# A change to a kernel

A Trainium2 kernel in raw Bass. Each change is traced through the code before it is run; then its result is given, and at the end why.

## The inputs

From the reference program:

~~~python
kernel_name = 'mk_conv_seq_d2_conv_nhwc192_r4_365d18'
~~~

The reference program's inputs, by name, type and shape:

~~~text
x: float32 [32, 56, 56, 48]
L0_conv_norm1_w: float32 [48]
L0_conv_norm1_b: float32 [48]
L0_conv_qkv_w: float32 [48, 144]
L0_conv_qkv_b: float32 [144]
L0_conv_proj_w: float32 [48, 48]
L0_conv_proj_b: float32 [48]
L0_conv_rpb_table: float32 [169, 6]
L0_conv_norm2_w: float32 [48]
L0_conv_norm2_b: float32 [48]
L0_conv_fc1_w: float32 [48, 192]
L0_conv_fc1_b: float32 [192]
L0_conv_fc2_w: float32 [192, 48]
L0_conv_fc2_b: float32 [48]
L1_conv_ln1_g: float32 [48]
L1_conv_ln1_b: float32 [48]
L1_conv_ln2_g: float32 [48]
L1_conv_ln2_b: float32 [48]
L1_conv_w_qkv_w: float32 [48, 144]
L1_conv_w_qkv_b: float32 [144]
L1_conv_w_proj_w: float32 [48, 48]
L1_conv_w_proj_b: float32 [48]
L1_conv_w_rel: float32 [169, 6]
L1_conv_s_qkv_w: float32 [48, 144]
L1_conv_s_qkv_b: float32 [144]
L1_conv_s_proj_w: float32 [48, 48]
L1_conv_s_proj_b: float32 [48]
L1_conv_s_rel: float32 [169, 6]
L1_conv_mlp_w1: float32 [48, 192]
L1_conv_mlp_b1: float32 [192]
L1_conv_mlp_w2: float32 [192, 48]
L1_conv_mlp_b2: float32 [48]
L1_conv_rel_index: int32 [49, 49]
~~~

## The kernel

This version passes the check below. Parts that the changes do not touch are left out, as marked.

~~~python
from contextlib import ExitStack
import numpy as np
import concourse.bass as bass
from concourse import mybir
B, H, W, C = 32, 56, 56, 48
HEADS, WIN, SHIFT = 6, 7, 3
D = C // HEADS
N = WIN * WIN
HID = 4 * C
REL = (2 * WIN - 1) ** 2
EPS = 1e-5
HI = 64
R = HI + C
M2 = HI + N
PAIRS = B // 2
G = H // WIN
STEPS = PAIRS * G
TOK = WIN * W
P = W // WIN
HN = HEADS * N
IMG = H * W
TP, TK = 98, 4
NPH = 3
UN = 8
XB = 8
HP = HEADS // 2
VC = HP * C
class Step:
    def __init__(self, u, c, t=0):
        self.u, self.c, self.t = u, c, t
    def val(self, scale, add):
        return self.u * (UN * scale) + (self.c * scale + add)
    def uses(self, of):
        return self.u * (UN // of) + self.c // of
    def last(self):
        return isinstance(self.u, int) and self.t == NPH - 1 and UN * self.u + self.c == STEPS - 1
    def next(self):
        if isinstance(self.u, int) and UN * self.u + self.c == STEPS - 1:
            return Step(0, 0, self.t + 1)
        return Step(self.u, self.c + 1, self.t)
    def before(self, n):
        return isinstance(self.u, int) and self.t == 0 and UN * self.u + self.c < n
    def mod(self, of):
        return self.c % of
def build(nc, A, out):
    fp32, i32, fp32r = mybir.dt.float32, mybir.dt.int32, mybir.dt.float32r
    ALU, ACT, AX = mybir.AluOpType, mybir.ActivationFunctionType, mybir.AxisListType
    ctx = ExitStack()
    with ctx:
        def sb(name, shape, dt=fp32):
            return ctx.enter_context(nc.sbuf_tensor(name, shape, dt))
        def sem(name):
            return ctx.enter_context(nc.semaphore(name))
# ... lines 54 to 57 left out
        PH = [
# ... lines 59 to 64 left out
            dict(mlp1, wqkv=L1 + "s_qkv_w", bqkv=L1 + "s_qkv_b", wp=L1 + "s_proj_w",
                 bp=L1 + "s_proj_b", table=L1 + "s_rel", shift=SHIFT, neg=-1e9),
        ]
        assert len(PH) == NPH
        scratch = [nc.dram_tensor(f"xT{k}", (PAIRS, R, IMG), fp32, kind="Internal").ap()
                   for k in range(NPH + 1)]
# ... lines 71 to 76 left out
        ones = sb("ones", [R, R])
        headmask = sb("headmask", [R, HEADS])
        eps = sb("eps", [R, 1])
        kcol = sb("kcol", [128, 2])
        regions = sb("regions", [M2, 3, N])
        wq = sb("wq", [R, NPH, R])
        wk = sb("wk", [R, NPH, R])
# ... lines 84 to 90 left out
        center_hi = sb("center_hi", [R, R], fp32r)
        w2 = sb("w2", [128, NPH, 3, R])
        GA1, BE1, GA2, BE2, BQ, BK, BV, BP, B2 = range(9)
        cols = sb("cols", [R, NPH, 9])
        b1c = sb("b1c", [128, NPH, 3])
        bias = sb("bias", [M2, NPH, 4, HN])
        Qbd = sb("Qbd", [R, 2, P, 128])
        V2 = sb("V2", [M2, 4, 2 * P, VC])
        E = sb("E", [M2, 2, P, HEADS, HI])
        oT = sb("oT", [R, P, N])
        with ExitStack() as early:
            def tmp(name, shape, dt=fp32):
                return early.enter_context(nc.sbuf_tensor(name, shape, dt))
# ... lines 104 to 109 left out
            oh_hi = tmp("oh_hi", [128, N * N])
            tab = tmp("tab", [128, NPH, 2, HEADS])
            neg = tmp("neg", [M2, NPH, 3, N])
        xin = sb("xin", [R, XB, TOK])
        x_hi, x_lo = sb("x_hi", [R, TOK], fp32r), sb("x_lo", [R, TOK], fp32r)
        x1_hi, x1_lo = sb("x1_hi", [R, TOK], fp32r), sb("x1_lo", [R, TOK], fp32r)
        xn1_hi, xn1_lo = sb("xn1_hi", [R, TOK], fp32r), sb("xn1_lo", [R, TOK], fp32r)
        xn2_hi, xn2_lo = sb("xn2_hi", [R, TOK], fp32r), sb("xn2_lo", [R, TOK], fp32r)
        sq1 = sb("sq1", [R, TOK])
        va1 = sb("va1", [R, TOK])
        rs1 = sb("rs1", [R, TOK])
        xn1 = sb("xn1", [R, P, WIN, WIN])
        KT = sb("KT", [R, P, N])
        Kbd = sb("Kbd", [R, 2, P, HEADS, N])
        S = sb("S", [M2, P, HEADS, N])
        mx = sb("mx", [M2, P * HEADS])
        sm = sb("sm", [M2, P * HEADS])
        rs = sb("rs", [M2, 2, P * HEADS])
        ET = sb("ET", [M2, 2, HP, M2])
        x1 = sb("x1", [R, 2, WIN, W])
        sq2 = sb("sq2", [R, TOK])
        va2 = sb("va2", [R, TOK])
        rs2 = sb("rs2", [R, TOK])
        xn2 = sb("xn2", [R, TOK])
        hT = sb("hT", [128, 3, TOK])
        xout = sb("xout", [R, 2, TOK])
        bank = [ctx.enter_context(nc.psum_tensor(f"bank{k}", [128, 512], fp32)) for k in range(8)]
        pS, pT, pO0, pO1, pA0, pA1, pD0, pD1 = bank
        pO = [pO0, pO1]
        def strided(ap, dims):
            return bass.AP(ap.tensor, ap.offset, [list(ap.ap[0])] + [list(d) for d in dims])
        zeroed = sem("zeroed")
        const_in = sem("const_in")
        par_in = sem("par_in")
        idx_in = sem("idx_in")
        onehot = sem("onehot")
        tab_mm = sem("tab_mm")
        set_up = sem("set_up")
        bias_mm = sem("bias_mm")
        fold = sem("fold")
        tm_in = [sem(f"tm_in{b}") for b in range(4)]
        tz_done, tr_done, cm_done = sem("tz_done"), sem("tr_done"), sem("cm_done")
        cm_out = [sem(f"cm_out{b}") for b in range(4)]
        cm_in = [sem(f"cm_in{b}") for b in range(4)]
        tr2_done, to_done = sem("tr2_done"), sem("to_done")
        to_out = [sem(f"to_out{b}") for b in range(4)]
        xin_in = [sem(f"xin_in{b}") for b in range(XB)]
# ... lines 157 to 161 left out
        kbd_done, v_done = sem("kbd_done"), sem("v_done")
        s_mm, s_done = sem("s_mm"), sem("s_done")
        mx_done, sub_done, exp_done, sum_done, rcp_done, norm_done = (
            sem(n) for n in ("mx_done", "sub_done", "exp_done", "sum_done", "rcp_done", "norm_done"))
        tr_mm, et_done = sem("tr_mm"), sem("et_done")
        pv_mm = sem("pv_mm")
        oT_done, oT1_done = sem("oT_done"), sem("oT1_done")
        proj_mm, x1_done, ctr2_mm, sq2_done, var2_mm, va2_done, rs2_done, xn2_done = (
# ... lines 170 to 173 left out
        x_lo_done, xn1_lo_done, x1_lo_done, xn2_lo_done = (
            sem(n + "_lo_done") for n in ("x", "xn1", "x1", "xn2"))
        fc1_mm, gelu_done = sem("fc1_mm"), sem("gelu_done")
        fc2_mm, x2_done = sem("fc2_mm"), sem("x2_done")
        def col(t, j, v, o=0):
            return [(cols[r:r + C, t, j:j + 1], v[o:o + C].rearrange("(c a) -> c a", a=1)) for r in (0, HI)]
        def diag(tile, t, src):
            return [(tile[r:r + C, t, r:r + C], src) for r in (0, HI)]
        par = []
        for t, ph in enumerate(PH):
            wqkv, bqkv = A[ph["wqkv"]], A[ph["bqkv"]]
            for k, tile in enumerate((wq, wk, wvr)):
                par += diag(tile, t, wqkv[:, k * C:(k + 1) * C])
            par += diag(wp, t, A[ph["wp"]])
            for j, v, o in ((GA1, ph["g1"], 0), (BE1, ph["b1"], 0), (GA2, ph["g2"], 0), (BE2, ph["b2"], 0),
                            (BQ, ph["bqkv"], 0), (BK, ph["bqkv"], C), (BV, ph["bqkv"], 2 * C),
                            (BP, ph["bp"], 0), (B2, ph["c2"], 0)):
                par += col(t, j, A[v], o)
            for k, lo, r, h0, n in ((0, 0, 0, 0, 128), (1, 0, 0, 128, 64), (1, 64, HI, 0, 64), (2, 0, HI, 64, 128)):
                par.append((w1[r:r + C, t, k, lo:lo + n], A[ph["w1"]][:, h0:h0 + n]))
                par.append((w2[lo:lo + n, t, k, r:r + C], A[ph["w2"]][h0:h0 + n, :]))
                par.append((b1c[lo:lo + n, t, k:k + 1], A[ph["c1"]][h0:h0 + n].rearrange("(c a) -> c a", a=1)))
            par.append((tab[:, t, 0, :], A[ph["table"]][0:128, :]))
# ... lines 197 to 200 left out
        TABLES = [("rel_const", [0]), (L1 + "rel_index", [1, 2])]
        CLEARED = [tz, wq, wk, wvr, wp, w1, w2, cols, b1c, tab, bias, neg, Qbd, V2, E, oT]
        def flat(tile):
            ap = tile[:]
            n = 1
            for d in ap.shape[1:]:
                n *= d
            return strided(ap, [[1, n]])
# ... lines 209 to 213 left out
            def peeled(i):
                iteration(*(Step(0, (i + k) % STEPS, (i + k) // STEPS) if 0 <= i + k < NPH * STEPS else None
                            for k in ahead))
# ... lines 217 to 224 left out
        SPLIT = WIN - SHIFT
        def piece(k, j, part):
            s = PH[j.t]["shift"]
            pair, g = j.val(1, 0) // G, j.val(1, 0) % G
            if part == 0:
                return scratch[k][bass.ds(pair, 1), :, bass.ds(g * TOK + s * W, SPLIT * W)]\
                    .rearrange("a r n -> (a r) n")
            if s:
                g, at = (j.val(1, 1)) % G, 0
            else:
                at = SPLIT * W
            return scratch[k][bass.ds(pair, 1), :, bass.ds(g * TOK + at, SHIFT * W)]\
                .rearrange("a r n -> (a r) n")
        def of_step(dram, j):
            pair, g = j.val(1, 0) // G, j.val(1, 0) % G
            return dram[bass.ds(pair, 1), bass.ds(g, 1)].rearrange("a b p i e -> (a b p) i e")
        def mine(part):
            return slice(0, SPLIT * W) if part == 0 else slice(SPLIT * W, TOK)
        def gv(j, scale=1, add=0):
            return j.val(scale, add + j.t * STEPS * scale)
        @block.sync
# ... lines 246 to 248 left out
            def load_x(j):
                b = j.mod(4)
                if not j.before(4):
                    sp.wait_ge(tz_done, j.val(1, -3))
                sp.dma_start(tm[:, b], of_step(x_tm, j))\
                  .then_inc(tm_in[b], 16)
            for c in range(4):
                load_x(Step(0, c))
            def load_index(k):
                index = A[TABLES[k][0]]
                if len(index.shape) == 2:
                    index = index.rearrange("a b -> (a b)")
                sp.dma_start(idx_i[:, :], index.rearrange("(a n) -> a n", a=1).to_broadcast([128, N * N]))\
                  .then_inc(idx_in, 16)
# ... lines 263 to 273 left out
            def load(j):
                b = j.mod(XB)
                if not j.before(XB):
                    sp.wait_ge(x1_done, gv(j, 1, 1 - XB))
                if j.t:
                    done = (j.val(1, 0) // G) * G + (G + (j.t - 1) * STEPS)
                    for k in range(2):
                        sp.wait_ge(out_st[k], done * 16)
                for part in range(2):
                    sp.dma_start(xin[:, b, mine(part)], piece(j.t, j, part)).then_inc(xin_in[b], 16)
            def store(j):
                t = j.t
                b = j.mod(2)
                sp.wait_ge(x2_done, gv(j, 1, 1))
                for part in range(2):
                    sp.dma_start(piece(j.t + 1, j, part), xout[:, b, mine(part)]).then_inc(out_st[b], 16)
            load(Step(0, 0))
            load(Step(0, 1))
            def iteration(a, b, c, d, e):
                if a and not a.last() and not a.next().last():
                    load(a.next().next())
                if e:
                    store(e)
# ... lines 297 to 299 left out
            def load_cm(j):
                b = j.mod(4)
                if not j.before(4):
                    sp.wait_ge(tr2_done, j.val(1, -3))
                sp.dma_start(cm[:, b], scratch[NPH][bass.ds(j.val(1, 0) // G, 1), :, bass.ds((j.val(1, 0) % G) * TOK, TOK)]
                             .rearrange("a r n -> (a r) n")).then_inc(cm_in[b], 16)
# ... lines 306 to 311 left out
        def _(pool):
# ... lines 313 to 315 left out
            def store_cm(j):
                b = j.mod(4)
                pool.wait_ge(cm_done, j.val(1, 1))
                pool.dma_start(scratch[0][bass.ds(j.val(1, 0) // G, 1), :, bass.ds((j.val(1, 0) % G) * TOK, TOK)]
                               .rearrange("a r n -> (a r) n"), cm[:, b]).then_inc(cm_out[b], 16)
# ... lines 321 to 325 left out
            def norm(j, q):
                b = j.mod(2)
                pool.wait_ge(rcp_done, gv(j, 4, q + 1))
                e = strided(E[:, b, 2 * q, 0, 0:1], [[HI, 2 * HEADS], [1, N]])
                r = strided(rs[:, b, 2 * HEADS * q:2 * HEADS * q + 1], [[1, 2 * HEADS], [0, N]])
                pool.tensor_tensor(e, e, r, ALU.mult).then_inc(norm_done, 1)
            def spread_k(j, half):
                if half == 0:
                    pool.wait_ge(kT_done, gv(j, 1, 1))
                p0 = half * P // 2
                k = strided(KT[:, p0, 0:1], [[N, P // 2], [0, HEADS], [1, N]])
                m = strided(headmask[:, 0:1], [[0, P // 2], [1, HEADS], [0, N]])
                pool.tensor_tensor(Kbd[:, j.mod(2), p0:p0 + P // 2], k, m, ALU.mult).then_inc(kbd_done, 1)
            def low(j, x, hi, lo, hi_done, done):
                pool.wait_ge(hi_done, gv(j, 1, 1))
                pool.tensor_tensor(lo[:, :], x, hi[:, :].bitcast(fp32), ALU.subtract).then_inc(done, 1)
            def iteration(a, b, c, d, e):
                if a:
                    low(a, xin[:, a.mod(XB)], x_hi, x_lo, x_hi_done, x_lo_done)
                if c:
                    norm(c, 2)
                    norm(c, 3)
                if b:
                    norm(b, 0)
                if a:
                    spread_k(a, 0)
                if b:
                    norm(b, 1)
                if d:
                    low(d, x1[:, d.mod(2)].rearrange("p r c -> p (r c)"), x1_hi, x1_lo, x1_hi_done, x1_lo_done)
                if a:
                    spread_k(a, 1)
            sweep(pool, iteration)
        @block.scalar
        def _(act):
            act.wait_ge(zeroed, len(CLEARED) + 1)
            for to, of in par:
                act.dma_start(to, of).then_inc(par_in, 16)
            act.preload_act_table_set("natural_log_exp_and_others")
            def evac_et(j, p):
                act.wait_ge(tr_mm, gv(j, P, p + 1))
                act.activation(flat3(ET[:, p % 2]), pT[0:M2, 0:HP * M2], ACT.Copy).then_inc(et_done, 1)
            def flat3(ap):
                return strided(ap, [[1, HP * M2]])
            def evac_o(j):
                act.wait_ge(pv_mm, gv(j, P, P))
                act.activation(strided(oT[0:C, 0, 0:1], [[1, TOK]]), pO0[0:C, 0:TOK],
                               ACT.Identity, bias=cols[0:C, j.t, BV:BV + 1]).then_inc(oT_done, 1)
            def square(j, mm, src, dst, done):
                act.wait_ge(mm, gv(j, 1, 1))
                act.activation(dst[:, :], src[0:R, 0:TOK], ACT.Square).then_inc(done, 1)
            def inverse_std(j, mm, src, va, rstd, va_done, done):
                act.wait_ge(mm, gv(j, 1, 1))
                act.activation(va[:, :], src[0:R, 0:TOK], ACT.Ln, bias=eps[:, 0:1], scale=1.0 / C ** 3).then_inc(va_done, 1)
                act.wait_ge(va_done, gv(j, 1, 1))
                act.activation(rstd[:, :], va[:, :], ACT.Exp, scale=-0.5).then_inc(done, 1)
            def exps(j, q):
                act.wait_ge(sub_done, gv(j, 4, q + 1))
                e = strided(E[:, j.mod(2), 2 * q, 0, 0:1], [[HI, 2 * HEADS], [1, N]])
                s = strided(S[:, 2 * q, 0, 0:1], [[N, 2 * HEADS], [1, N]])
                act.activation(e, s, ACT.Exp).then_inc(exp_done, 1)
            def evac_k(j):
                t = j.t
                act.wait_ge(k_mm, gv(j, 1, 1))
                act.activation(flat(KT), pA0[0:R, 0:TOK], ACT.Identity, bias=cols[:, t, BK:BK + 1]).then_inc(kT_done, 1)
            def evac_q(j):
                t = j.t
                act.wait_ge(q_mm, gv(j, 1, 1))
                for r in (0, HI):
                    src = pA1[r:r + C, 0:TOK].rearrange("p (a n) -> p a n", n=N)
                    ins = act.activation(Qbd[r:r + C, j.mod(2), :, r:r + N], src, ACT.Identity,
                                         bias=cols[r:r + C, t, BQ:BQ + 1])
                ins.then_inc(q_done, 1)
            def evac_v(j, half):
                act.wait_ge(v_mm, gv(j, 2, half + 1))
                src_bank = (pA1, pA0)[half]
                for odd in range(2):
                    src = strided(src_bank[0:N, odd * D:odd * D + 1], [[C, P], [2 * D, HP], [1, D]])
                    dst = strided(V2[HI * odd:HI * odd + N, j.mod(4), half * P, odd * D:odd * D + 1],
                                  [[VC, P], [C + 2 * D, HP], [1, D]])
                    ins = act.activation(dst, src, ACT.Copy)
                ins.then_inc(v_done, 1)
            def hidden(j, k):
                t, gelu = j.t, PH[j.t]["gelu"]
                act.wait_ge(fc1_mm, gv(j, 3, k + 1))
                act.activation(hT[:, k], (pD0, pD1, pD0)[k][:, 0:TOK], gelu, bias=b1c[:, t, k:k + 1])\
                   .then_inc(gelu_done, 1)
            def iteration(a, b, c, d, e):
                for p in range(P):
                    if c:
                        evac_et(c, p)
                    if p == 0:
                        if e:
                            square(e, ctr2_mm, pD1, sq2, sq2_done)
                        if d:
                            evac_o(d)
                        if c:
                            exps(c, 3)
                    if p == 1:
                        if a:
                            square(a, ctr1_mm, pA0, sq1, sq1_done)
                        if e:
                            inverse_std(e, var2_mm, pD0, va2, rs2, va2_done, rs2_done)
                    if p == 2:
                        if b:
                            exps(b, 0)
                        if a:
                            inverse_std(a, var1_mm, pA1, va1, rs1, va1_done, rs1_done)
                    if p == 3:
                        if e:
                            hidden(e, 0)
                            hidden(e, 1)
                    if p == 4:
                        if e:
                            hidden(e, 2)
                            act.preload_act_table_set("natural_log_exp_and_others")
                        if b:
                            exps(b, 1)
                    if p == 5:
                        if a:
                            evac_k(a)
                            evac_q(a)
                    if p == 6:
                        if b:
                            exps(b, 2)
                    if p == 7:
                        if a:
                            evac_v(a, 0)
                            evac_v(a, 1)
            sweep(act, iteration)
            def store_tm(j):
                b = j.mod(4)
                act.wait_ge(to_done, j.val(1, 1))
                act.dma_start(of_step(o_tm, j), tm[:, b])\
                   .then_inc(to_out[b], 16)
            for c in range(UN):
                store_tm(Step(0, c))
            with act.Fori(1, STEPS // UN) as u:
                for c in range(UN):
                    store_tm(Step(u, c))
            for b in range(4):
                act.wait_ge(to_out[b], 16 * STEPS // 4)
        @block.vector
        def _(dve):
            chained = [0]
            def chain(ins):
                chained[0] += 1
                ins.then_inc(fold, 1)
                dve.wait_ge(fold, chained[0])
            def spread_x(j):
                b = j.mod(4)
                dve.wait_ge(tm_in[b], 16 * j.uses(4) + 16)
                if not j.before(4):
                    dve.wait_ge(tr_done, j.val(1, -3))
                src = strided(tm[:, b, 0, 0:1], [[C, TK], [TK * C, 2], [1, C]])
                dst = strided(tz[:, b, 0, 0:1], [[128, TK], [HI, 2], [1, C]])
                dve.tensor_copy(dst, src).then_inc(tz_done, 1)
            def evac_cm(j):
                b = j.mod(4)
                dve.wait_ge(tr_done, j.val(1, 1))
                if not j.before(4):
                    dve.wait_ge(cm_out[b], j.uses(4) * 16)
                src = strided(bank[j.mod(2)][0:R, 0:1], [[1, TP], [TP, TK]])
                dve.tensor_copy(strided(cm[:, b, 0:1], [[TK, TP], [1, TK]]), src).then_inc(cm_done, 1)
            dve.wait_ge(zeroed, 1)
# ... lines 491 to 500 left out
            dve.wait_ge(const_in, 16 * len(consts))
            for t, ph in enumerate(PH):
                for r in (0, HI):
                    chain(dve.tensor_scalar(neg[r:r + N, t], regions[r:r + N], ph["neg"], None, ALU.mult))
            tables = 0
            for k, (_, ts_) in enumerate(TABLES):
                dve.wait_ge(idx_in, 16 * (k + 1))
                chain(dve.tensor_copy(idx_f[:, :], idx_i[:, :]))
                if k:
                    dve.wait_ge(tab_mm, 1)
                dve.tensor_scalar(oh_lo[:, :], idx_f[:, :], kcol[:, 0:1], None, ALU.is_equal)
                dve.tensor_scalar(oh_hi[:, :], idx_f[:, :], kcol[:, 1:2], None, ALU.is_equal).then_inc(onehot, 1)
                for t in ts_:
                    tables += 1
                    dve.wait_ge(tab_mm, tables)
                    for r in (0, HI):
                        src = strided(bank[2 + t][r:r + N, 0:1], [[1, HEADS], [HEADS, N]])
                        chain(dve.tensor_copy(bias[r:r + N, t, 0].rearrange("p (h m) -> p h m", m=N), src))
                        for kind in range(1, 4):
                            if PH[t]["shift"]:
                                dve.tensor_tensor(
                                    bias[r:r + N, t, kind].rearrange("p (h m) -> p h m", m=N),
                                    bias[r:r + N, t, 0].rearrange("p (h m) -> p h m", m=N),
                                    strided(neg[r:r + N, t, kind - 1, 0:1], [[0, HEADS], [1, N]]), ALU.add)
            dve.wait_ge(bias_mm, NPH)
            QS = float(D) ** -0.5
            for t in range(NPH):
                m = bank[6]
                o = 8 * t
                chain(dve.tensor_tensor(cols[:, t, BQ:BV + 1], cols[:, t, BQ:BV + 1], m[0:R, o:o + 3], ALU.add))
                chain(dve.tensor_scalar(cols[:, t, BQ:BQ + 1], cols[:, t, BQ:BQ + 1], QS, None, ALU.mult))
                chain(dve.tensor_tensor(b1c[:, t], b1c[:, t], m[:, o + 3:o + 6], ALU.add))
                ga = cols[:, t, GA1:GA1 + 1]
                dve.tensor_scalar(wq[:, t], wq[:, t], ga, QS / C, ALU.mult, ALU.mult)
                dve.tensor_scalar(wk[:, t], wk[:, t], ga, 1.0 / C, ALU.mult, ALU.mult)
                dve.tensor_scalar(wv[:, t].rearrange("p (i c) -> p i c", i=2),
                                  strided(wvr[:, t, 0:1], [[HI, 2], [1, C]]), ga, 1.0 / C, ALU.mult, ALU.mult)
                chain(dve.tensor_scalar(w1[:, t], w1[:, t], cols[:, t, GA2:GA2 + 1], 1.0 / C, ALU.mult, ALU.mult))
            for w, hi, lo in ((w1, w1_hi, w1_lo), (wq, wq_hi, wq_lo), (wk, wk_hi, wk_lo)):
                chain(dve.tensor_copy(flat(hi), flat(w)))
                chain(dve.tensor_tensor(flat(lo), flat(w), flat(hi).bitcast(fp32), ALU.subtract))
            dve.tensor_copy(center_hi[:, :], center[:, :]).then_inc(set_up, 1)
            for b in range(4):
                dve.wait_ge(cm_out[b], 16 * STEPS // 4)
            def scores(j, p):
                t, s = j.t, PH[j.t]["shift"]
                dve.wait_ge(s_mm, gv(j, P, p + 1))
                if s:
                    last = (j.val(1, 0) % G + 1) // G
                    kind = 2 * last + (1 if p == P - 1 else 0)
                    bi = strided(bias[:, t, bass.ds(kind, 1), 0:1], [[1, HN]])
                else:
                    bi = bias[:, t, 0]
                if p % 2 == 0 and not (j.before(1)):
                    dve.wait_ge(exp_done, gv(j, 4, p // 2 - 3))
                dve.tensor_tensor(strided(S[:, p, 0, 0:1], [[1, HN]]), pS[0:M2, 0:HN], bi, ALU.add)\
                   .then_inc(s_done, 1)
            def group(q):
                return strided(S[:, 2 * q, 0, 0:1], [[N, 2 * HEADS], [1, N]])
            def maxima(j, q):
                dve.wait_ge(s_done, gv(j, P, 2 * q + 2))
                dve.tensor_reduce(mx[:, 2 * HEADS * q:2 * HEADS * (q + 1)], group(q), AX.X, ALU.max)\
                   .then_inc(mx_done, 1)
            def less_maxima(j, q):
                dve.wait_ge(mx_done, gv(j, 4, q + 1))
                mb = strided(mx[:, 2 * HEADS * q:2 * HEADS * q + 1], [[1, 2 * HEADS], [0, N]])
                dve.tensor_tensor(group(q), group(q), mb, ALU.subtract).then_inc(sub_done, 1)
            def evac_o(j):
                dve.wait_ge(pv_mm, gv(j, P, P))
                dve.tensor_scalar(strided(oT[HI:R, 0, 0:1], [[1, TOK]]), pO1[0:C, 0:TOK],
                                  cols[HI:R, j.t, BV:BV + 1], None, ALU.add).then_inc(oT1_done, 1)
            def sums(j, q):
                dve.wait_ge(exp_done, gv(j, 4, q + 1))
                e = strided(E[:, j.mod(2), 2 * q, 0, 0:1], [[HI, 2 * HEADS], [1, N]])
                dve.tensor_reduce(sm[:, 2 * HEADS * q:2 * HEADS * (q + 1)], e, AX.X, ALU.add)\
                   .then_inc(sum_done, 1)
            def inverse_sums(j, q):
                h = slice(2 * HEADS * q, 2 * HEADS * (q + 1))
                dve.wait_ge(sum_done, gv(j, 4, q + 1))
                dve.reciprocal(rs[:, j.mod(2), h], sm[:, h]).then_inc(rcp_done, 1)
            def normal1(j):
                t, s = j.t, PH[j.t]["shift"]
                dve.wait_ge(rs1_done, gv(j, 1, 1))
                def windows(p0, n, j0, c0, w):
                    src = [[WIN, n], [W, WIN], [1, w]]
                    return dve.tensor_tensor(
                        strided(xn1[:, p0, 0, j0:j0 + 1], [[N, n], [WIN, WIN], [1, w]]),
                        strided(pA0[0:R, c0:c0 + 1], src), strided(rs1[:, c0:c0 + 1], src), ALU.mult)
                if s:
                    windows(0, P - 1, 0, s, WIN)
                    windows(P - 1, 1, 0, W - WIN + s, WIN - s)
                    ins = windows(P - 1, 1, WIN - s, 0, s)
                else:
                    ins = windows(0, P, 0, 0, WIN)
                ins.then_inc(xn1_done, 1)
            def residual1(j):
                t, s = j.t, PH[j.t]["shift"]
                dve.wait_ge(proj_mm, gv(j, 1, 1))
                if not j.before(2):
                    dve.wait_ge(x2_done, gv(j, 1, -1))
                to = x1[:, j.mod(2)]
                y = pD0[0:R, 0:TOK].rearrange("p (r c) -> p r c", r=WIN)
                x = xin[:, j.mod(XB)].rearrange("p (r c) -> p r c", r=WIN)
                bp = cols[:, t, BP:BP + 1]
                ins = dve.scalar_tensor_tensor(to[:, :, s:W], y[:, :, 0:W - s], bp, x[:, :, s:W], ALU.add, ALU.add)
                if s:
                    ins = dve.scalar_tensor_tensor(to[:, :, 0:s], y[:, :, W - s:W], bp, x[:, :, 0:s],
                                                   ALU.add, ALU.add)
                ins.then_inc(x1_done, 1)
            def normal2(j):
                dve.wait_ge(rs2_done, gv(j, 1, 1))
                dve.tensor_tensor(xn2[:, :], pD1[0:R, 0:TOK], rs2[:, :], ALU.mult).then_inc(xn2_done, 1)
            def residual2(j):
                t = j.t
                b = j.mod(2)
                dve.wait_ge(fc2_mm, gv(j, 1, 1))
                if not j.before(2):
                    dve.wait_ge(out_st[b], j.uses(2) * 32 + t * 32 * STEPS // 2)
                dve.wait_ge(x1_done, gv(j, 1, 1))
                dve.scalar_tensor_tensor(xout[:, b], pD1[0:R, 0:TOK], cols[:, t, B2:B2 + 1],
                                         x1[:, j.mod(2)].rearrange("p r c -> p (r c)"), ALU.add, ALU.add)\
                   .then_inc(x2_done, 1)
            def high(j, ready, x, hi, done):
                dve.wait_ge(ready, gv(j, 1, 1))
                dve.tensor_copy(hi[:, :], x).then_inc(done, 1)
            def high_x(j):
                dve.wait_ge(xin_in[j.mod(XB)], j.uses(XB) * 32 + 32 + j.t * 32 * STEPS // XB)
                if not j.before(1):
                    dve.wait_ge(ctr1_mm, gv(j, 1, 0))
                dve.tensor_copy(x_hi[:, :], xin[:, j.mod(XB)]).then_inc(x_hi_done, 1)
            def parts(j, ready, x, hi, lo, hi_done, done):
                high(j, ready, x, hi, hi_done)
                dve.wait_ge(hi_done, gv(j, 1, 1))
                dve.tensor_tensor(lo[:, :], x, hi[:, :].bitcast(fp32), ALU.subtract).then_inc(done, 1)
            def iteration(a, b, c, d, e):
                for p in range(P):
                    if b:
                        scores(b, p)
                    if p == 0:
                        if a and a.before(1):
                            high_x(a)
                        if c:
                            less_maxima(c, 3)
                            inverse_sums(c, 2)
                        if d:
                            evac_o(d)
                    if p == 1:
                        if b:
                            maxima(b, 0)
                        if c:
                            sums(c, 3)
                        if b:
                            less_maxima(b, 0)
                        if c:
                            inverse_sums(c, 3)
                    if p == 2:
                        if e:
                            normal2(e)
                            parts(e, xn2_done, xn2[:, :], xn2_hi, xn2_lo, xn2_hi_done, xn2_lo_done)
                    if p == 3:
                        if b:
                            maxima(b, 1)
                            sums(b, 0)
                    if p == 4:
                        if b:
                            less_maxima(b, 1)
                            inverse_sums(b, 0)
                        if a:
                            normal1(a)
                            parts(a, xn1_done, flat(xn1), xn1_hi, xn1_lo, xn1_hi_done, xn1_lo_done)
                    if p == 5:
                        if b:
                            maxima(b, 2)
                            sums(b, 1)
                            less_maxima(b, 2)
                            inverse_sums(b, 1)
                    if p == 6:
                        if d:
                            residual1(d)
                            high(d, x1_done, x1[:, d.mod(2)].rearrange("p r c -> p (r c)"), x1_hi, x1_hi_done)
                    if p == 7:
                        if e:
                            residual2(e)
                        if b:
                            maxima(b, 3)
                        if a and not a.last():
                            high_x(a.next())
                        if b:
                            sums(b, 2)
            sweep(dve, iteration)
            def gather_tm(j):
                b = j.mod(4)
                dve.wait_ge(tr2_done, j.val(1, 1))
                if not j.before(4):
                    dve.wait_ge(to_out[b], 16 * j.uses(4))
                src = strided(bank[j.mod(2)][0:TP, 0:1], [[R, TK], [HI, 2], [1, C]])
                dst = strided(tm[:, b, 0, 0:1], [[C, TK], [TK * C, 2], [1, C]])
                dve.tensor_copy(dst, src).then_inc(to_done, 1)
# ... lines 699 to 704 left out
        def _(pe):
            mm = pe.matmul
            pe.wait_ge(const_in, 16 * len(consts))
            def transpose_x(j):
                b = j.mod(4)
                pe.wait_ge(tz_done, j.val(1, 1))
                if not j.before(2):
                    pe.wait_ge(cm_done, j.val(1, -1))
                for k in range(TK):
                    last = pe.transpose(bank[j.mod(2)][0:R, k * TP:(k + 1) * TP], tz[:, b, k, 0:R], ident[0:TP, 0:TP])
                last.then_inc(tr_done, 1)
            for c in range(UN):
                transpose_x(Step(0, c))
# ... lines 718 to 722 left out
            for k, (_, ts_) in enumerate(TABLES):
                pe.wait_ge(onehot, k + 1)
                for t in ts_:
                    for r in (0, HI):
                        for m in range(N):
                            o = bank[2 + t][r:r + N, HEADS * m:HEADS * (m + 1)]
                            mm(o, strided(oh_lo[:, m:m + 1], [[N, N]]), tab[:, t, 0], start=True, stop=False)
                            last = mm(o, strided(oh_hi[:, m:m + 1], [[N, N]]), tab[:, t, 1], start=False, stop=True)
                    last.then_inc(tab_mm, 1)
            for t in range(NPH):
                o = 8 * t
                be1, be2 = cols[:, t, BE1:BE1 + 1], cols[:, t, BE2:BE2 + 1]
                for i, w in enumerate((wq, wk, wvr)):
                    mm(bank[6][0:R, o + i:o + i + 1], w[:, t], be1, start=True, stop=True)
                for k in range(3):
                    last = mm(bank[6][:, o + 3 + k:o + 4 + k], w1[:, t, k], be2, start=True, stop=True)
                last.then_inc(bias_mm, 1)
            def transposes(j, p):
                if p % 2 == 0:
                    pe.wait_ge(norm_done, gv(j, 4, p // 2 + 1))
                if not (j.before(1) and p == 0):
                    pe.wait_ge(et_done, gv(j, P, p))
                for k in range(HP):
                    last = pe.transpose(pT[0:M2, k * M2:(k + 1) * M2],
                                        strided(E[:, j.mod(2), p, 2 * k, 0:1], [[1, M2]]), ident[0:M2, 0:M2])
                last.then_inc(tr_mm, 1)
            def scores(j, p):
                if p == 0:
                    pe.wait_ge(q_done, gv(j, 1, 1))
                if p % (P // 2) == 0:
                    pe.wait_ge(kbd_done, gv(j, 2, 1 + 2 * p // P))
                if not (j.before(1) and p == 0):
                    pe.wait_ge(s_done, gv(j, P, p))
                mm(pS[0:M2, 0:HN], Qbd[:, j.mod(2), p, 0:M2],
                   strided(Kbd[:, j.mod(2), p, 0, 0:1], [[1, HN]]), start=True, stop=True).then_inc(s_mm, 1)
            def values(j, p):
                pe.wait_ge(et_done, gv(j, P, p + 1))
                if p == 0:
                    pe.wait_ge(v_done, gv(j, 2, 2))
                    if not j.before(1):
                        pe.wait_ge(oT_done, gv(j, 1, 0))
                        pe.wait_ge(oT1_done, gv(j, 1, 0))
                for w in range(2):
                    for k in range(HP):
                        last = mm(pO[w][0:C, N * p:N * (p + 1)],
                                  V2[:, j.mod(4), 2 * p + w, C * k:C * (k + 1)],
                                  ET[:, p % 2, k, HI * w:HI * w + N], start=(k == 0), stop=(k == HP - 1))
                last.then_inc(pv_mm, 1)
            def one_pass(to, w, x, start, stop):
                return mm(to, w, x, start=start, stop=stop)
            def split_product(to, w, hi, lo, hi_done, lo_done, j):
                pe.wait_ge(hi_done, gv(j, 1, 1))
                one_pass(to, w[:, :], hi[:, :], True, False)
                pe.wait_ge(lo_done, gv(j, 1, 1))
                return one_pass(to, w[:, :], lo[:, :], False, True)
            def center1(j):
                if not j.before(1):
                    pe.wait_ge(v_done, gv(j, 2, 0))
                split_product(pA0[0:R, 0:TOK], center_hi, x_hi, x_lo, x_hi_done, x_lo_done, j).then_inc(ctr1_mm, 1)
            def var1(j):
                pe.wait_ge(sq1_done, gv(j, 1, 1))
                mm(pA1[0:R, 0:TOK], ones[:, :], sq1[:, :], start=True, stop=True).then_inc(var1_mm, 1)
            def query_key(j):
                t = j.t
                pe.wait_ge(xn1_hi_done, gv(j, 1, 1))
                for to, hi, lo in ((pA1, wq_hi, wq_lo), (pA0, wk_hi, wk_lo)):
                    one_pass(to[0:R, 0:TOK], hi[:, t], xn1_hi[:, :], True, False)
                    one_pass(to[0:R, 0:TOK], lo[:, t], xn1_hi[:, :], False, False)
                pe.wait_ge(xn1_lo_done, gv(j, 1, 1))
                one_pass(pA1[0:R, 0:TOK], wq_hi[:, t], xn1_lo[:, :], False, True).then_inc(q_mm, 1)
                one_pass(pA0[0:R, 0:TOK], wk_hi[:, t], xn1_lo[:, :], False, True).then_inc(k_mm, 1)
            def value(j, half):
                t = j.t
                pe.wait_ge((q_done, kT_done)[half], gv(j, 1, 1))
                for i in range(P // 2):
                    x = strided(xn1[:, half * P // 2 + i, 0, 0:1], [[1, N]])
                    last = mm((pA1, pA0)[half][0:N, 2 * C * i:2 * C * (i + 1)], x,
                              wv[:, t], start=True, stop=True)
                last.then_inc(v_mm, 1)
            def project(j):
                t = j.t
                pe.wait_ge(oT_done, gv(j, 1, 1))
                pe.wait_ge(oT1_done, gv(j, 1, 1))
                if not j.before(1):
                    pe.wait_ge(gelu_done, gv(j, 3, 0))
                rolled = strided(oT[:, 0, 0:1], [[WIN, WIN], [N, P], [1, WIN]])
                mm(pD0[0:R, 0:TOK], wp[:, t], rolled, start=True, stop=True).then_inc(proj_mm, 1)
            def center2(j):
                pe.wait_ge(x1_done, gv(j, 1, 1))
                if not j.before(1):
                    pe.wait_ge(x2_done, gv(j, 1, 0))
                split_product(pD1[0:R, 0:TOK], center_hi, x1_hi, x1_lo, x1_hi_done, x1_lo_done, j).then_inc(ctr2_mm, 1)
            def var2(j):
                pe.wait_ge(sq2_done, gv(j, 1, 1))
                mm(pD0[0:R, 0:TOK], ones[:, :], sq2[:, :], start=True, stop=True).then_inc(var2_mm, 1)
            def up(j, chunks):
                t = j.t
                pe.wait_ge(xn2_hi_done, gv(j, 1, 1))
                to = [(pD0, pD1, pD0)[k][:, 0:TOK] for k in range(3)]
                if 2 in chunks:
                    pe.wait_ge(gelu_done, gv(j, 3, 1))
                for k in chunks:
                    one_pass(to[k], w1_hi[:, t, k], xn2_hi[:, :], True, False)
                    one_pass(to[k], w1_lo[:, t, k], xn2_hi[:, :], False, False)
                pe.wait_ge(xn2_lo_done, gv(j, 1, 1))
                for k in chunks:
                    one_pass(to[k], w1_hi[:, t, k], xn2_lo[:, :], False, True).then_inc(fc1_mm, 1)
            def down(j):
                t = j.t
                for k in range(3):
                    pe.wait_ge(gelu_done, gv(j, 3, max(k, 1) + 1))
                    last = mm(pD1[0:R, 0:TOK], w2[:, t, k], hT[:, k], start=(k == 0), stop=(k == 2))
                last.then_inc(fc2_mm, 1)
            def iteration(a, b, c, d, e):
                for p in range(P):
                    if c:
                        transposes(c, p)
                    if b:
                        scores(b, p)
                    if p == 1:
                        if a:
                            center1(a)
                        if e:
                            var2(e)
                    if p == 2:
                        if a:
                            var1(a)
                    if p == 4:
                        if e:
                            up(e, (2,))
                    if p == 5:
                        if d:
                            project(d)
                    if p == 6:
                        if e:
                            down(e)
                    if p == 7:
                        if a:
                            value(a, 0)
                            value(a, 1)
                    if c and p:
                        values(c, p - 1)
                    if p == 0 and d:
                        values(d, P - 1)
                    if p == 0 and e:
                        center2(e)
                    if p == 3 and e:
                        up(e, (0, 1))
                    if p == 5 and a:
                        query_key(a)
            sweep(pe, iteration)
            pe.wait_ge(x2_done, NPH * STEPS)
            def transpose_out(j):
                b = j.mod(4)
                pe.wait_ge(cm_in[b], 16 * j.uses(4) + 16)
                if not j.before(2):
                    pe.wait_ge(to_done, j.val(1, -1))
                for k in range(TK):
                    last = pe.transpose(bank[j.mod(2)][0:TP, k * R:(k + 1) * R],
                                        strided(cm[:, b, k:k + 1], [[TK, TP]]), ident[0:R, 0:R])
                last.then_inc(tr2_done, 1)
            for c in range(UN):
                transpose_out(Step(0, c))
# ... lines 886 to 888 left out
def constants():
    eye = np.eye(128, dtype=np.float32)
    center = np.zeros((R, R), np.float32)
    ones = np.zeros((R, R), np.float32)
    headmask = np.zeros((R, HEADS), np.float32)
    for r in (0, HI):
        ones[r:r + C, r:r + C] = 1.0
        center[r:r + C, r:r + C] = C * np.eye(C) - 1.0
        for h in range(HEADS):
            headmask[r + D * h:r + D * (h + 1), h] = 1.0
    kcol = np.stack([np.arange(128), np.arange(128) + 128], 1).astype(np.float32)
# ... lines 900 to 906 left out
def kernel(**inputs):
    import concourse.bacc as bacc
    from concourse.bass_utils import run_bass_kernel_spmd
    nc = bacc.Bacc("TRN2", target_bir_lowering=False, num_devices=1)
    arrays, aps = {}, {}
    for name, a in {**inputs, **constants()}.items():
        a = np.ascontiguousarray(a)
        arrays[f"in_{name}"] = a
        aps[name] = nc.dram_tensor(f"in_{name}", a.shape, mybir.dt.from_np(a.dtype), kind="ExternalInput").ap()
    out = nc.dram_tensor("out", (B, H, W, C), mybir.dt.float32, kind="ExternalOutput").ap()
# ... lines 917 to 920 left out
~~~

## The check

Each version is built for the chip and then run in the instruction-level simulator with its race detector on. The run must end, and the outputs must be finite and agree with the reference within bounds. A version can fail by a data race, a semaphore race, a deadlock, NaN or inf, wrong values, a read of memory that it has not written, or a refusal by the build. The simulator fills memory that was never written with NaN and refuses most reads of bytes that still belong to an earlier tile.

## Change 1, to the kernel above

~~~diff
--- before.py
+++ after.py
@@ -125,7 +125,7 @@
         mx = sb("mx", [M2, P * HEADS])
         sm = sb("sm", [M2, P * HEADS])
         rs = sb("rs", [M2, 2, P * HEADS])
-        ET = sb("ET", [M2, 2, HP, M2])
+        ET = sb("ET", [M2, 4, HP, M2])
         x1 = sb("x1", [R, 2, WIN, W])
         sq2 = sb("sq2", [R, TOK])
         va2 = sb("va2", [R, TOK])
@@ -134,8 +134,8 @@
         hT = sb("hT", [128, 3, TOK])
         xout = sb("xout", [R, 2, TOK])
         bank = [ctx.enter_context(nc.psum_tensor(f"bank{k}", [128, 512], fp32)) for k in range(8)]
-        pS, pT, pO0, pO1, pA0, pA1, pD0, pD1 = bank
-        pO = [pO0, pO1]
+        pS0, pT, pO, pS1, pA0, pA1, pD0, pD1 = bank
+        pS = [pS0, pS1]
         def strided(ap, dims):
             return bass.AP(ap.tensor, ap.offset, [list(ap.ap[0])] + [list(d) for d in dims])
         zeroed = sem("zeroed")
@@ -364,12 +364,12 @@
             act.preload_act_table_set("natural_log_exp_and_others")
             def evac_et(j, p):
                 act.wait_ge(tr_mm, gv(j, P, p + 1))
-                act.activation(flat3(ET[:, p % 2]), pT[0:M2, 0:HP * M2], ACT.Copy).then_inc(et_done, 1)
+                act.activation(flat3(ET[:, p % 4]), pT[0:M2, 0:HP * M2], ACT.Copy).then_inc(et_done, 1)
             def flat3(ap):
                 return strided(ap, [[1, HP * M2]])
             def evac_o(j):
-                act.wait_ge(pv_mm, gv(j, P, P))
-                act.activation(strided(oT[0:C, 0, 0:1], [[1, TOK]]), pO0[0:C, 0:TOK],
+                act.wait_ge(pv_mm, gv(j, P // 2, P // 2))
+                act.activation(strided(oT[0:C, 0, 0:1], [[1, TOK]]), pO[0:C, 0:TOK],
                                ACT.Identity, bias=cols[0:C, j.t, BV:BV + 1]).then_inc(oT_done, 1)
             def square(j, mm, src, dst, done):
                 act.wait_ge(mm, gv(j, 1, 1))
@@ -517,11 +517,14 @@
                         src = strided(bank[2 + t][r:r + N, 0:1], [[1, HEADS], [HEADS, N]])
                         chain(dve.tensor_copy(bias[r:r + N, t, 0].rearrange("p (h m) -> p h m", m=N), src))
                         for kind in range(1, 4):
-                            if PH[t]["shift"]:
+                            masked = kind if r else (0, 0, 2, 2)[kind]
+                            if PH[t]["shift"] and not masked:
+                                dve.tensor_copy(bias[r:r + N, t, kind], bias[r:r + N, t, 0])
+                            elif PH[t]["shift"]:
                                 dve.tensor_tensor(
                                     bias[r:r + N, t, kind].rearrange("p (h m) -> p h m", m=N),
                                     bias[r:r + N, t, 0].rearrange("p (h m) -> p h m", m=N),
-                                    strided(neg[r:r + N, t, kind - 1, 0:1], [[0, HEADS], [1, N]]), ALU.add)
+                                    strided(neg[r:r + N, t, masked - 1, 0:1], [[0, HEADS], [1, N]]), ALU.add)
             dve.wait_ge(bias_mm, NPH)
             QS = float(D) ** -0.5
             for t in range(NPH):
@@ -544,16 +547,17 @@
                 dve.wait_ge(cm_out[b], 16 * STEPS // 4)
             def scores(j, p):
                 t, s = j.t, PH[j.t]["shift"]
-                dve.wait_ge(s_mm, gv(j, P, p + 1))
+                if p % 2 == 0:
+                    dve.wait_ge(s_mm, gv(j, P // 2, p // 2 + 1))
                 if s:
                     last = (j.val(1, 0) % G + 1) // G
-                    kind = 2 * last + (1 if p == P - 1 else 0)
+                    kind = 2 * last + (1 if p >= P - 2 else 0)
                     bi = strided(bias[:, t, bass.ds(kind, 1), 0:1], [[1, HN]])
                 else:
                     bi = bias[:, t, 0]
                 if p % 2 == 0 and not (j.before(1)):
                     dve.wait_ge(exp_done, gv(j, 4, p // 2 - 3))
-                dve.tensor_tensor(strided(S[:, p, 0, 0:1], [[1, HN]]), pS[0:M2, 0:HN], bi, ALU.add)\
+                dve.tensor_tensor(strided(S[:, p, 0, 0:1], [[1, HN]]), pS[p % 2][0:M2, 0:HN], bi, ALU.add)\
                    .then_inc(s_done, 1)
             def group(q):
                 return strided(S[:, 2 * q, 0, 0:1], [[N, 2 * HEADS], [1, N]])
@@ -566,8 +570,8 @@
                 mb = strided(mx[:, 2 * HEADS * q:2 * HEADS * q + 1], [[1, 2 * HEADS], [0, N]])
                 dve.tensor_tensor(group(q), group(q), mb, ALU.subtract).then_inc(sub_done, 1)
             def evac_o(j):
-                dve.wait_ge(pv_mm, gv(j, P, P))
-                dve.tensor_scalar(strided(oT[HI:R, 0, 0:1], [[1, TOK]]), pO1[0:C, 0:TOK],
+                dve.wait_ge(pv_mm, gv(j, P // 2, P // 2))
+                dve.tensor_scalar(strided(oT[HI:R, 0, 0:1], [[1, TOK]]), pO[HI:R, 0:TOK],
                                   cols[HI:R, j.t, BV:BV + 1], None, ALU.add).then_inc(oT1_done, 1)
             def sums(j, q):
                 dve.wait_ge(exp_done, gv(j, 4, q + 1))
@@ -746,27 +750,33 @@
                     last = pe.transpose(pT[0:M2, k * M2:(k + 1) * M2],
                                         strided(E[:, j.mod(2), p, 2 * k, 0:1], [[1, M2]]), ident[0:M2, 0:M2])
                 last.then_inc(tr_mm, 1)
-            def scores(j, p):
+            def before_scores(j, p):
                 if p == 0:
                     pe.wait_ge(q_done, gv(j, 1, 1))
                 if p % (P // 2) == 0:
                     pe.wait_ge(kbd_done, gv(j, 2, 1 + 2 * p // P))
                 if not (j.before(1) and p == 0):
                     pe.wait_ge(s_done, gv(j, P, p))
-                mm(pS[0:M2, 0:HN], Qbd[:, j.mod(2), p, 0:M2],
-                   strided(Kbd[:, j.mod(2), p, 0, 0:1], [[1, HN]]), start=True, stop=True).then_inc(s_mm, 1)
+            def scores(j, p):
+                for half in range(2):
+                    for w in range(2):
+                        r = HI * w
+                        last = mm(pS[w][HI * half:HI * half + HI, 0:HN], Qbd[r:r + C, j.mod(2), p + half, r:r + HI],
+                                  strided(Kbd[r:r + C, j.mod(2), p + half, 0, 0:1], [[1, HN]]), start=True, stop=True)
+                last.then_inc(s_mm, 1)
             def values(j, p):
-                pe.wait_ge(et_done, gv(j, P, p + 1))
+                pe.wait_ge(et_done, gv(j, P, p + 2))
                 if p == 0:
                     pe.wait_ge(v_done, gv(j, 2, 2))
                     if not j.before(1):
                         pe.wait_ge(oT_done, gv(j, 1, 0))
                         pe.wait_ge(oT1_done, gv(j, 1, 0))
-                for w in range(2):
+                for half in range(2):
                     for k in range(HP):
-                        last = mm(pO[w][0:C, N * p:N * (p + 1)],
-                                  V2[:, j.mod(4), 2 * p + w, C * k:C * (k + 1)],
-                                  ET[:, p % 2, k, HI * w:HI * w + N], start=(k == 0), stop=(k == HP - 1))
+                        for w in range(2):
+                            last = mm(pO[HI * w:HI * w + C, N * (p + half):N * (p + half + 1)],
+                                      V2[:, j.mod(4), 2 * (p + half) + w, C * k:C * (k + 1)],
+                                      ET[:, (p + w) % 4, k, HI * half:HI * half + N], start=(k == 0), stop=(k == HP - 1))
                 last.then_inc(pv_mm, 1)
             def one_pass(to, w, x, start, stop):
                 return mm(to, w, x, start=start, stop=stop)
@@ -829,15 +839,18 @@
                     one_pass(to[k], w1_hi[:, t, k], xn2_lo[:, :], False, True).then_inc(fc1_mm, 1)
             def down(j):
                 t = j.t
-                for k in range(3):
-                    pe.wait_ge(gelu_done, gv(j, 3, max(k, 1) + 1))
-                    last = mm(pD1[0:R, 0:TOK], w2[:, t, k], hT[:, k], start=(k == 0), stop=(k == 2))
-                last.then_inc(fc2_mm, 1)
+                pe.wait_ge(gelu_done, gv(j, 3, 2))
+                mm(pD1[0:R, 0:TOK], w2[:, t, 1], hT[:, 1], start=True, stop=False)
+                pe.wait_ge(gelu_done, gv(j, 3, 3))
+                mm(pD1[0:C, 0:TOK], w2[:, t, 0, 0:C], hT[:, 0], start=False, stop=True)
+                mm(pD1[HI:R, 0:TOK], w2[:, t, 2, HI:R], hT[:, 2], start=False, stop=True).then_inc(fc2_mm, 1)
             def iteration(a, b, c, d, e):
                 for p in range(P):
+                    if b and p % 2 == 0:
+                        before_scores(b, p)
                     if c:
                         transposes(c, p)
-                    if b:
+                    if b and p % 2 == 0:
                         scores(b, p)
                     if p == 1:
                         if a:
@@ -860,10 +873,10 @@
                         if a:
                             value(a, 0)
                             value(a, 1)
-                    if c and p:
-                        values(c, p - 1)
+                    if c and p in (2, 4, 6):
+                        values(c, p - 2)
                     if p == 0 and d:
-                        values(d, P - 1)
+                        values(d, P - 2)
                     if p == 0 and e:
                         center2(e)
                     if p == 3 and e:
~~~

### Trace

**Step 1, the hunks.**
- `ET` grows from 2 to 4 slots.
- Bank 3 becomes `pS1`, bank 2 the single `pO`, and `pS` is a list of banks 0 and 3.
- ACT `evac_et` writes `ET[:, p % 4]`. ACT `evac_o` reads `pO[0:C]` and waits for 4 counts of `pv_mm` per step.
- The `bias` set-up picks `masked` per partition half and adds a `tensor_copy`.
- DVE `scores` waits on `s_mm` for even p only, tests `p >= P - 2`, and reads `pS[p % 2]`.
- DVE `evac_o` reads `pO[HI:R]`.
- PE `scores` is split into `before_scores` and four 48x64 matmuls. `values` handles two windows per call. `down` runs chunk 1, then 0 and 2 on partition halves. `iteration` is rescheduled.

**Step 2, meaning of S.** Before, `S[:, p]` held window p, with image 0 in partitions 0-48 and image 1 in 64-112. Now `pS[w][HI * half:...]` receives `Qbd[r:r + C, ..., p + half, r:r + HI]` times `Kbd[r:r + C, ..., p + half]` with r = 64w. So bank w holds image w, window p in the lower half and p+1 in the upper. DVE at index p reads `pS[p % 2]`, so `S[:, p + w]` is image w. For p=6, S[6] is image 0 with windows 6 and 7, and S[7] is image 1 with the same windows.
Shapes are lhsT [48,64], rhs [48,294], out [64,294], 1176 bytes and so one bank. Qbd is 128 wide, so r:r+64 ends at 128. Columns 49-63 and 113-127 are never written by `evac_q`, but `Qbd` stands in `CLEARED`. Rows 49-63 are therefore zeros, and DVE's read of 0:113 finds every row written.

**Step 3, is the tiling legal?** Row tiles start at 0 and 64, column tiles at 0 and 64. The Trainium skill (TensorE page) takes the row from the operands' start partition and the column from the output's, at multiples of 32. The sharper question is two row tiles in one PSUM bank, which the PSUM page says collide. Row tile 0 always writes `pS0` and row tile 64 always writes `pS1`, so they never share a bank. Each matmul is a complete start/stop group; the halves lie in different quadrants, so one `first_mm` does not clear the other's bits.

**Step 4, s_mm and s_done.** `last.then_inc(s_mm, 1)` gives 4 per step. DVE waits for `gv(j, P // 2, p // 2 + 1)`: step 0 gives 1,2,3,4, step 1 starts at 5. Odd p has no wait, but the p-1 wait on the same queue covers all four matmuls, since the TensorE page says MATMULs complete in program order, concurrent tiles included. In reverse, `before_scores` waits for `s_done` at 8j+p: for p=2, both reads of the first pair. `scores` follows it, so neither bank is overwritten while being read. `kbd_done` at p=0 covers windows 0-3 and at p=4 windows 4-7; pairs (2,3) and (6,7) lie inside.

**Step 5, bias.** Kinds are 2*last + column flag. For p=6 and 7 the flag is 1, with window 6 below and window 7 above. The lower half needs kind 1 to mean unmasked and 3 to mean 2: `(0, 0, 2, 2)[kind]` gives 0, 2, 2 for kinds 1, 2, 3. The upper half keeps 1, 2, 3. For p below 6 only kinds 0 and 2 occur, equal in both halves. The copy for kind 1 reads `bias[..., 0]`, whose writer is in `chain`, with a wait on its own increment. Later chained DVE instructions stand between these writes and the sweep's reads. The contents of `regions` are in left-out lines; the old layout needed the same masks in both halves.

**Step 6, values.** E[:, p+w] transposed gives columns HI*half for window p+half of image w. The code reads `ET[:, (p + w) % 4, k, HI * half:HI * half + N]` with `V2[..., 2 * (p + half) + w, ...]`. `value` lays out windows with two images each, so that index is window p+half, image w. Output goes to partitions HI*w, columns N*(p+half), as `evac_o` expects.
Does interleaving w within k break accumulation? Partitions 0-47 touch quadrants 0 and 1, partitions 64-111 touch 2 and 3; the PSUM page makes groups in different quadrants independent. Halves run one after the other, and a cleared bit loses no finished data. Both column tiles use the whole row span, so sharing the bank is allowed.

**Step 7, ET reuse.** `values(c,0)` waits for et count 2 and reads slots 0,1; it is issued at p=2. Slot 0 is next written by `evac_et(c,4)`, after `tr_mm` from transposes at p=4, later on PE. Slots 2,3: read by `values(c,2)` at p=4, rewritten after transposes 6 and 7. Across steps, `values(c,4)` at p=6 precedes the next transposes 0 and 1, and `values(d,6)` at p=0 precedes transposes 2 and 3. In-order PE completion makes `tr_mm` cover each earlier read. All 339 columns of a slot are written by its evacuation.

**Step 8, pO.** `pv_mm` rises 4 per step; both engines wait for 4j+4. `values(c,0)` waits for `oT_done` and `oT1_done` of the preceding step before overwriting. ACT reads 0-47 and DVE reads 64-111 of one bank, possibly together. Is that a conflict? The PSUM page measures different quadrants of a bank as clean. Partitions now match for DVE's input, output and `cols[HI:R]`.

**Step 9, deadlock walk.** At p=0, `before_scores(b,0)` needs q, kbd and s counts from the preceding iteration. Then `scores`, and `values(d,6)` needs et 8 of d, evacuated at ACT's preceding p=7. DVE's p=0 `evac_o(d)` then passes, letting `scores(b,1)` run, which frees PE at p=2.
At p=4 PE needs s_done 4; DVE p=2 needs `rs2_done`, from `var2` issued at PE p=1. At p=6 it needs DVE's p=5 score, behind `normal1` at p=4, which needs `var1` from PE p=2. DVE `maxima(b,2)` at p=5 needs s_done 6, pairs already issued. The waits moved ahead of `transposes` depend on none of those transposes. No cycle appears. `sweep` is left out; the printed calls keep the same c-to-d handover.

**Step 10, down.** `w2` chunk 0 fills only columns 0:48 and chunk 2 only 64:112; chunk 1 fills both. Chunk 1 with start=True at M=112 sets bits in all four quadrants; the two others add to their halves. Wait 2 means hidden 1 has read `pD1` and written hT[:,1]; wait 3 covers hT[:,2]. Rows 48-63 get zeros from chunk 1, so `residual2` reads written data there. The matmuls with stop=True do not write them, but on the chip, by the PSUM page, `last_mm` has no observable effect and a synchronised partial read is allowed.

**Step 11, remainder.** Banks 2 and 3 serve set-up. Their first sweep writes follow `q_done`, which depends on `xn1_hi_done` from DVE after its set-up reads. `ET` adds 2712 bytes per partition; the total cannot be formed from the printed lines.

**Step 12, weighing.** No fault was found. The riskiest new access is the pair of `pO` reads by ACT and DVE in one bank, closed by disjoint quadrants and by the two oT waits in `values`. Next is the row-tiled score pair, closed by `pS[w]`. Remaining doubt lies with space and the simulator's view of the split accumulation in `down`. The forecast is a pass.

Verdict before the run: it passes the check (chance of passing: 87 in 100).

### Result

The version passed the check. It also gave the right result on a Trainium2 chip.

## Why change 1 passed

A near version read memory that it had not written, or went out of bounds:

~~~text
RuntimeError: Attempt to read data for psum tensor bank3 (id: 4) accessed memory that's partially uninitialized
~~~

From that version to this one:

~~~diff
--- before.py
+++ after.py
@@ -762,5 +762,5 @@
                     for w in range(2):
                         r = HI * w
-                        last = mm(pS[w][HI * half:HI * half + N, 0:HN], Qbd[r:r + C, j.mod(2), p + half, r:r + N],
+                        last = mm(pS[w][HI * half:HI * half + HI, 0:HN], Qbd[r:r + C, j.mod(2), p + half, r:r + HI],
                                   strided(Kbd[r:r + C, j.mod(2), p + half, 0, 0:1], [[1, HN]]), start=True, stop=True)
                 last.then_inc(s_mm, 1)
~~~

The place most likely to break is the new score product's row coverage. DVE `scores` reads `pS[p % 2][0:M2, 0:HN]`, partitions 0-112, in both banks. PE fills them in two column halves, so every partition from 0 to 112 must be written. The line that ensures it is `mm(pS[w][HI * half:HI * half + HI, 0:HN], Qbd[r:r + C, j.mod(2), p + half, r:r + HI]`: each half writes 64 rows, and the 15 extra `Qbd` columns are zeros because `Qbd` stands in `CLEARED`.

The near version wrote `N` = 49 rows per half, so partitions 49-63 were left out. Its message names `bank3`, which is `pS1`. Bank 0 had those rows from `transpose_x`, which writes `bank[j.mod(2)][0:R, ...]` over 4 x 98 = 392 columns, more than the 294 read. Bank 3 in set-up was written only at `bank[2 + t][r:r + N, ...]`. The reader is likely DVE `scores` at p = 1; the message does not name it.

The deciding rule, that no unwritten PSUM byte may be read, comes from the check and the message. The two row tiles, with no wait between them, also use different banks, `pS[w]`; the Trainium skill's PSUM page says that different row tiles cannot access the same bank at the same time.

The trace in hindsight. Step 2 decided it: it saw that columns 49-63 of `Qbd` are zeros and that "DVE's read of 0:113 finds every row written", which is exactly what the near version lacked. Recounted: 8 windows in 4 pairs, 4 counts of `s_mm` and of `pv_mm` per step, 339 columns per `ET` slot and 2 x 339 x 4 = 2712 added bytes. The result settles the doubts of step 12: the space fits, and the simulator accepts the split accumulation in `down`. Steps 5 and 9 leaned on left-out lines for `regions` and `sweep`, and said so; the run bears both out.

To carry over. When one matmul is split into partition halves of a PSUM bank, check that the halves cover every partition the later read spans, gap rows included, and whether an earlier use of that bank, rather than this write, filled the gap.
